# One-hot lookups regrouped into one- and two-table units, with the tail's work buffers placed inside the table staging ring

A Trainium2 kernel in raw Bass, reviewed for correctness before it was run.

## The reference

~~~python
import numpy as np
import jax
import jax.numpy as jnp
def _softmax(x, axis=-1):
    return jax.nn.softmax(x, axis=axis)
def _gelu(x):
    return jax.nn.gelu(x, approximate=True)
def _silu(x):
    return jax.nn.silu(x)
def _sigmoid(x):
    return jax.nn.sigmoid(x)
def _layernorm(x, axis=-1, eps=1e-05):
    m = jnp.mean(x, axis=axis, keepdims=True)
    v = jnp.var(x, axis=axis, keepdims=True)
    return (x - m) / jnp.sqrt(v + eps)
def _scatter_add(tgt, idx, src, axis=0):
    return tgt.at[idx].add(src)
def _segment_sum(src, seg, n):
    return jax.ops.segment_sum(src, seg, n)
kernel_name = 'mk_dlrm_tower_d1_rec_r8_26dd7d'
def setup_inputs(seed: int=0):
    np.random.seed(seed)
    _w = jnp.asarray
    def _rec_inputs():
        import jax
        import jax.numpy as jnp
        _tk = jax.random.key(seed)
        ids = jnp.stack([jax.random.randint(jax.random.fold_in(_tk, 200 + f), (512,), 0, v, jnp.int32) for f, v in enumerate([1250, 1250, 12500, 1000, 1000, 1250, 125000, 1250, 1000, 1250, 1000, 1000, 1250, 12500, 1000, 1250, 12500, 1000, 12500, 1000, 1000, 12500, 12500, 12500, 1000, 1000])], axis=1)
        tbl_0 = 0.05 * jax.random.normal(jax.random.fold_in(_tk, 500 + 0), (1250, 128), jnp.float32)
        tbl_1 = 0.05 * jax.random.normal(jax.random.fold_in(_tk, 500 + 1), (1250, 128), jnp.float32)
        tbl_2 = 0.05 * jax.random.normal(jax.random.fold_in(_tk, 500 + 2), (12500, 128), jnp.float32)
        tbl_3 = 0.05 * jax.random.normal(jax.random.fold_in(_tk, 500 + 3), (1000, 128), jnp.float32)
        tbl_4 = 0.05 * jax.random.normal(jax.random.fold_in(_tk, 500 + 4), (1000, 128), jnp.float32)
        tbl_5 = 0.05 * jax.random.normal(jax.random.fold_in(_tk, 500 + 5), (1250, 128), jnp.float32)
        tbl_6 = 0.05 * jax.random.normal(jax.random.fold_in(_tk, 500 + 6), (125000, 128), jnp.float32)
        tbl_7 = 0.05 * jax.random.normal(jax.random.fold_in(_tk, 500 + 7), (1250, 128), jnp.float32)
        tbl_8 = 0.05 * jax.random.normal(jax.random.fold_in(_tk, 500 + 8), (1000, 128), jnp.float32)
        tbl_9 = 0.05 * jax.random.normal(jax.random.fold_in(_tk, 500 + 9), (1250, 128), jnp.float32)
        tbl_10 = 0.05 * jax.random.normal(jax.random.fold_in(_tk, 500 + 10), (1000, 128), jnp.float32)
        tbl_11 = 0.05 * jax.random.normal(jax.random.fold_in(_tk, 500 + 11), (1000, 128), jnp.float32)
        tbl_12 = 0.05 * jax.random.normal(jax.random.fold_in(_tk, 500 + 12), (1250, 128), jnp.float32)
        tbl_13 = 0.05 * jax.random.normal(jax.random.fold_in(_tk, 500 + 13), (12500, 128), jnp.float32)
        tbl_14 = 0.05 * jax.random.normal(jax.random.fold_in(_tk, 500 + 14), (1000, 128), jnp.float32)
        tbl_15 = 0.05 * jax.random.normal(jax.random.fold_in(_tk, 500 + 15), (1250, 128), jnp.float32)
        tbl_16 = 0.05 * jax.random.normal(jax.random.fold_in(_tk, 500 + 16), (12500, 128), jnp.float32)
        tbl_17 = 0.05 * jax.random.normal(jax.random.fold_in(_tk, 500 + 17), (1000, 128), jnp.float32)
        tbl_18 = 0.05 * jax.random.normal(jax.random.fold_in(_tk, 500 + 18), (12500, 128), jnp.float32)
        tbl_19 = 0.05 * jax.random.normal(jax.random.fold_in(_tk, 500 + 19), (1000, 128), jnp.float32)
        tbl_20 = 0.05 * jax.random.normal(jax.random.fold_in(_tk, 500 + 20), (1000, 128), jnp.float32)
        tbl_21 = 0.05 * jax.random.normal(jax.random.fold_in(_tk, 500 + 21), (12500, 128), jnp.float32)
        tbl_22 = 0.05 * jax.random.normal(jax.random.fold_in(_tk, 500 + 22), (12500, 128), jnp.float32)
        tbl_23 = 0.05 * jax.random.normal(jax.random.fold_in(_tk, 500 + 23), (12500, 128), jnp.float32)
        tbl_24 = 0.05 * jax.random.normal(jax.random.fold_in(_tk, 500 + 24), (1000, 128), jnp.float32)
        tbl_25 = 0.05 * jax.random.normal(jax.random.fold_in(_tk, 500 + 25), (1000, 128), jnp.float32)
        _rk = jax.random.fold_in(_tk, 7)
        r_dense_features = -0.000520686 + 1.00062 * jax.random.normal(jax.random.fold_in(_rk, 101), (512, 128), jnp.float32)
        W_top1 = 0.0405887 * jax.random.normal(jax.random.fold_in(_tk, 801), (607, 512), jnp.float32)
        W_top2 = 0.0441942 * jax.random.normal(jax.random.fold_in(_tk, 802), (512, 256), jnp.float32)
        W_top3 = 0.0625 * jax.random.normal(jax.random.fold_in(_tk, 803), (256, 1), jnp.float32)
        b_top1 = jnp.zeros((512,), jnp.float32)
        b_top2 = jnp.zeros((256,), jnp.float32)
        return (r_dense_features, ids, tbl_0, tbl_1, tbl_2, tbl_3, tbl_4, tbl_5, tbl_6, tbl_7, tbl_8, tbl_9, tbl_10, tbl_11, tbl_12, tbl_13, tbl_14, tbl_15, tbl_16, tbl_17, tbl_18, tbl_19, tbl_20, tbl_21, tbl_22, tbl_23, tbl_24, tbl_25, W_top1, b_top1, W_top2, b_top2, W_top3)
    r_dense_features, ids, tbl_0, tbl_1, tbl_2, tbl_3, tbl_4, tbl_5, tbl_6, tbl_7, tbl_8, tbl_9, tbl_10, tbl_11, tbl_12, tbl_13, tbl_14, tbl_15, tbl_16, tbl_17, tbl_18, tbl_19, tbl_20, tbl_21, tbl_22, tbl_23, tbl_24, tbl_25, W_top1, b_top1, W_top2, b_top2, W_top3 = _rec_inputs()
    def _L0_rec_setup():
        import jax, jax.numpy as jnp
        import numpy as np
        F = 26
        N = F + 1
        _TRIU_I, _TRIU_J = np.triu_indices(N, k=1)
        key = jax.random.key(seed)
        k1, k2 = jax.random.split(key)
        B, D = (2048, 128)
        dense_features = jax.random.normal(k1, (B, D), dtype=jnp.float32)
        sparse_features = jax.random.normal(k2, (B, F, D), dtype=jnp.float32)
        return {'dense_features': dense_features, 'sparse_features': sparse_features}
    _L0_rec_all = _L0_rec_setup()
    _L0_rec_in = {k: v for k, v in _L0_rec_all.items() if k in ()}
    del _L0_rec_all
    return {'r_dense_features': r_dense_features, 'ids': ids, 'tbl_0': tbl_0, 'tbl_1': tbl_1, 'tbl_2': tbl_2, 'tbl_3': tbl_3, 'tbl_4': tbl_4, 'tbl_5': tbl_5, 'tbl_6': tbl_6, 'tbl_7': tbl_7, 'tbl_8': tbl_8, 'tbl_9': tbl_9, 'tbl_10': tbl_10, 'tbl_11': tbl_11, 'tbl_12': tbl_12, 'tbl_13': tbl_13, 'tbl_14': tbl_14, 'tbl_15': tbl_15, 'tbl_16': tbl_16, 'tbl_17': tbl_17, 'tbl_18': tbl_18, 'tbl_19': tbl_19, 'tbl_20': tbl_20, 'tbl_21': tbl_21, 'tbl_22': tbl_22, 'tbl_23': tbl_23, 'tbl_24': tbl_24, 'tbl_25': tbl_25, 'W_top1': W_top1, 'b_top1': b_top1, 'W_top2': W_top2, 'b_top2': b_top2, 'W_top3': W_top3}
def reference(r_dense_features, ids, tbl_0, tbl_1, tbl_2, tbl_3, tbl_4, tbl_5, tbl_6, tbl_7, tbl_8, tbl_9, tbl_10, tbl_11, tbl_12, tbl_13, tbl_14, tbl_15, tbl_16, tbl_17, tbl_18, tbl_19, tbl_20, tbl_21, tbl_22, tbl_23, tbl_24, tbl_25, W_top1, b_top1, W_top2, b_top2, W_top3):
    import jax
    import jax.numpy as jnp
    def _L0_rec_ref(dense_features, sparse_features):
        import jax, jax.numpy as jnp
        import numpy as np
        F = 26
        N = F + 1
        _TRIU_I, _TRIU_J = np.triu_indices(N, k=1)
        combined = jnp.concatenate([dense_features[:, None, :], sparse_features], axis=1)
        interactions = jnp.einsum('bnd,bmd->bnm', combined, combined)
        interactions_flat = interactions[:, _TRIU_I, _TRIU_J]
        return jnp.concatenate([dense_features, interactions_flat], axis=1)
    e = jnp.stack([tbl_0[ids[:, 0]], tbl_1[ids[:, 1]], tbl_2[ids[:, 2]], tbl_3[ids[:, 3]], tbl_4[ids[:, 4]], tbl_5[ids[:, 5]], tbl_6[ids[:, 6]], tbl_7[ids[:, 7]], tbl_8[ids[:, 8]], tbl_9[ids[:, 9]], tbl_10[ids[:, 10]], tbl_11[ids[:, 11]], tbl_12[ids[:, 12]], tbl_13[ids[:, 13]], tbl_14[ids[:, 14]], tbl_15[ids[:, 15]], tbl_16[ids[:, 16]], tbl_17[ids[:, 17]], tbl_18[ids[:, 18]], tbl_19[ids[:, 19]], tbl_20[ids[:, 20]], tbl_21[ids[:, 21]], tbl_22[ids[:, 22]], tbl_23[ids[:, 23]], tbl_24[ids[:, 24]], tbl_25[ids[:, 25]]], axis=1)
    z = _L0_rec_ref(r_dense_features, e)
    z = z.reshape(z.shape[0], -1)
    h = jnp.concatenate([z, r_dense_features], axis=1)
    h = jnp.maximum(h @ W_top1 + b_top1, 0.0)
    h = jnp.maximum(h @ W_top2 + b_top2, 0.0)
    y = h @ W_top3
    return y
_drawn_inputs = setup_inputs
def setup_inputs(seed=0):
    import zlib
    import numpy as np
    out = dict(_drawn_inputs(seed))
    spreads = {'b_top1': (0.0, 0.1), 'b_top2': (0.0, 0.1)}
    factors = {}
    for name, (base, spread) in spreads.items():
        noise = np.random.default_rng([zlib.crc32(name.encode()), seed]).standard_normal(out[name].shape)
        drawn = base * np.exp(spread * noise) if base else spread * noise
        out[name] = jnp.asarray(drawn.astype(out[name].dtype))
    for name, factor in factors.items():
        out[name] = (out[name] * factor).astype(out[name].dtype)
    return out
~~~

## The kernel before

This version passed the check below.

~~~python
from contextlib import ExitStack
import numpy as np
import concourse.bass as bass
from concourse import mybir
ALU = mybir.AluOpType
ACT = mybir.ActivationFunctionType
F32 = mybir.dt.float32
F32R = mybir.dt.float32r
BF16 = mybir.dt.bfloat16
I32 = mybir.dt.int32
I16 = mybir.dt.int16
P = 128
B = 512
D = 128
F = 26
N = F + 1
NPAD = 32
RUN = 4
TILES = B // P
BANK = 512
H1, H2 = 512, 256
M1, M2 = H1 // P, H2 // P
ONEHOT_TABLES = [4, 10, 11, 17, 19, 20, 24, 25, 3, 8, 14, 0, 1, 5, 7]
VP = 125
CHUNKS = [8] * 11 + [10] * 4
CH = max(CHUNKS)
SIZES = sorted(set(CHUNKS))
FIRST_COLUMN = {c: sum(x + 1 for x in SIZES if x < c) for c in SIZES}
ROW_COLUMNS = sum(c + 1 for c in SIZES)
BEFORE_TABLE = [sum(c - 1 for c in CHUNKS[:h]) for h in range(len(CHUNKS))]
VP_A = VP // 16 * 16
NOH = len(ONEHOT_TABLES)
TABLE_RING = 4
WORK_RING = 2
ROWS_RING = 3
GATHERED = [f for f in range(F) if f not in ONEHOT_TABLES]
SOURCES = [f + 1 for f in GATHERED]
GROUP_SIZES = [4, 4, 3]
GROUP_STARTS = [sum(GROUP_SIZES[:i]) for i in range(len(GROUP_SIZES))]
GROUPS = [(t, SOURCES[i:i + k]) for t in range(TILES) for i, k in zip(GROUP_STARTS, GROUP_SIZES)]
assert sum(GROUP_SIZES) == len(SOURCES)
AFTER_LOOKUP = [[], [], [0], [], [1], [2], [], [3], [], [4], [5], [6], [], [7], [8]]
IN_GRAM = [[9], [10]]
BEFORE_GRAM = [[11], [], []]
ORDER = sum(AFTER_LOOKUP, []) + sum(IN_GRAM, []) + sum(BEFORE_GRAM, [])
assert ORDER == list(range(len(GROUPS)))
GROUPS_UP_TO = [sum(t <= tile for t, _ in GROUPS) for tile in range(TILES)]
WARM_UP = 10
HIGH, LOW = PARTS = range(2)
TRI = 3
TRIANGLE = []
_at = 0
for _i in range(0, N, TRI):
    TRIANGLE.append((_i, N - 1 - _i, _at))
    _at += TRI * (N - 1 - _i)
ZC = -(-_at // P)
ZUSED = _at
FIRST_COPIES = sum(at < P for _, _, at in TRIANGLE)
FIRST_ROWS = FIRST_COPIES * TRI
BY_VECTOR = len(TRIANGLE) - 2
def runs(features):
    out = []
    for slot, n in enumerate(features):
        if out and out[-1][1] + out[-1][2] == n:
            out[-1][2] += 1
        else:
            out.append([slot, n, 1])
    return out
def packed_w1(w1):
    first_row = [D + sum(N - 1 - a for a in range(i)) for i in range(N)]
    packed = np.zeros((ZC * P, H1), w1.dtype)
    for i, length, at in TRIANGLE:
        for u in range(TRI):
            left = N - 1 - (i + u)
            packed[at + u * length:at + u * length + left] = w1[first_row[i + u]:first_row[i + u] + left]
    chunks = list(packed.reshape(ZC, P, H1)) + [w1[0:D], w1[w1.shape[0] - D:]]
    return np.ascontiguousarray(np.stack(chunks, axis=1))
def build(nc, dense_by_column, ids, ids_by_table, tables, w1, w2, columns, identity, out):
    with ExitStack() as ctx:
        def sb(name, shape, dt):
            return ctx.enter_context(nc.sbuf_tensor(name, shape, dt))
        def sem(name):
            return ctx.enter_context(nc.semaphore(name))
        ident_sb = sb("ident_sb", [P, P], F32)
        row_id = sb("row_id", [P, ROW_COLUMNS], F32)
        distance = sb("distance", [VP, B], F32)
        first_abs = sb("first_abs", [P, 1], F32)
        ident = ident_sb[:, :]
        zeros = sb("zeros", [P, BANK], BF16)
        ids_sb = sb("ids_sb", [P, TILES, F], I32)
        dense_sb = sb("dense_sb", [D, B], F32)
        rows_sb = sb("rows_sb", [P, ROWS_RING, len(GATHERED), D], F32)
        xt = sb("xt", [P, B // RUN, N, RUN], F32)
        table_sb = sb("table_sb", [VP, TABLE_RING, CH * D], F32)
        parts_sb = [sb(f"part{i}_sb", [VP, WORK_RING, CH * D], F32R) for i in PARTS]
        idrow = sb("idrow", [P, TABLE_RING, B], I16)
        onehot = sb("onehot", [VP, WORK_RING, CH, B], F32R)
        zz = sb("zz", [P, N + 1, NPAD], F32)
        z = sb("z", [P, ZC * P], F32)
        zt = sb("zt", [P, 2, ZC, P], F32)
        h1 = sb("h1", [P, 2, M1, P], F32)
        h2 = sb("h2", [P, TILES, M2, P], F32)
        w1_sb = sb("w1_sb", [P, ZC + 2, H1], F32)
        w1d = sb("w1d", [P, H1], F32)
        w2_sb = sb("w2_sb", [P, M1, H2], F32)
        columns_sb = sb("columns_sb", [P, M1 + 2 * M2], F32)
        b1_sb = columns_sb[:, 0:M1]
        b2_sb = columns_sb[:, M1:M1 + M2]
        w3_sb = columns_sb[:, M1 + M2:M1 + 2 * M2]
        y_sb = sb("y_sb", [P, P], F32)
        def bank(name, banks=1):
            return ctx.enter_context(nc.psum_tensor(name, [P, banks, BANK], F32))
        ps_a = bank("ps_a", 2)
        ps_rows = bank("ps_rows", 2)
        ps_gram = bank("ps_gram", 2)
        ps_z = bank("ps_z")
        ps_h2 = bank("ps_h2")
        SPB = NPAD // 2
        ids_landed = sem("ids_landed")
        ident_landed = sem("ident_landed")
        row_id_ready = sem("row_id_ready")
        dense_landed = sem("dense_landed")
        w1_landed = sem("w1_landed")
        layers_landed = sem("layers_landed")
        idrow_landed = [sem(f"idrow_landed{i}") for i in range(TABLE_RING)]
        table_landed = [sem(f"table_landed{i}") for i in range(TABLE_RING)]
        group_landed = [sem(f"group_landed{g}") for g in range(len(GROUPS))]
        zeros_ready = sem("zeros_ready")
        gram_zeroed = sem("gram_zeroed")
        w1d_summed = sem("w1d_summed")
        onehot_ready = sem("onehot_ready")
        last_onehot_ready = sem("last_onehot_ready")
        dense_copied = sem("dense_copied")
        distance_ready = sem("distance_ready")
        part_ready = [sem(f"part{i}_ready") for i in PARTS]
        lookup_done = sem("lookup_done")
        lookup_copied = sem("lookup_copied")
        group_turned = sem("group_turned")
        group_copied = sem("group_copied")
        gram_done = sem("gram_done")
        blocks_turned = sem("blocks_turned")
        first_chunk_packed = sem("first_chunk_packed")
        triangle_packed = sem("triangle_packed")
        z_turned = sem("z_turned")
        z_copied = sem("z_copied")
        h1_done = sem("h1_done")
        h1_low_ready = sem("h1_low_ready")
        h1_high_ready = sem("h1_high_ready")
        h2_done = sem("h2_done")
        h2_ready = sem("h2_ready")
        y_done = sem("y_done")
        y_copied = sem("y_copied")
        stored = sem("stored")
        def diagonal(i, length):
            flat, step = zz[:, :, :].rearrange("p m n -> p (m n)"), NPAD + 1
            first = i * step + 1
            return flat[:, first:first + TRI * step].rearrange("p (r l) -> p r l", r=TRI)[:, :, 0:length]
        def z_bank(t, c):
            return ps_rows[:, 0, :] if t == TILES - 1 and c == 0 else ps_z[:, 0, :]
        def h2_block(t, m):
            return ps_rows[:, 1, 0:P] if t == TILES - 1 and m == M2 - 1 else ps_h2[:, 0, m * P:(m + 1) * P]
        def y_row(t):
            return ps_h2[NPAD * t:NPAD * t + 1, 0, H2:H2 + P]
        block = ctx.enter_context(nc.Block())
        @block.sync
        def _(sp):
            def load_table(h):
                s, f = h % TABLE_RING, ONEHOT_TABLES[h]
                if h >= TABLE_RING:
                    sp.wait_ge(lookup_done, h - TABLE_RING + 1)
                sp.dma_start(idrow[:, s, :], ids_by_table[h]).then_inc(idrow_landed[s], 16)
                n = CHUNKS[h] * D
                rows = tables[f].rearrange("(p c) d -> p (c d)", c=CHUNKS[h])
                sp.dma_start(table_sb[0:VP_A, s, 0:n], rows[0:VP_A, :]).then_inc(table_landed[s], 16)
                sp.dma_start(table_sb[VP_A:VP, s, 0:n], rows[VP_A:VP, :]).then_inc(table_landed[s], 16)
            sp.dma_start(ids_sb[:, :, :], ids).then_inc(ids_landed, 16)
            for h in range(1, TABLE_RING):
                load_table(h)
            sp.dma_start(dense_sb[:, :], dense_by_column).then_inc(dense_landed, 16)
            sp.dma_start(ident_sb[:, :], identity).then_inc(ident_landed, 16)
            for h in range(TABLE_RING, NOH):
                load_table(h)
            sp.dma_start(w1_sb[:, :, :], w1).then_inc(w1_landed, 16)
            sp.dma_start(w2_sb[:, :, :], w2).then_inc(layers_landed, 16)
            sp.dma_start(columns_sb[:, :], columns).then_inc(layers_landed, 16)
            sp.wait_ge(y_copied, TILES)
            sp.dma_start(out.rearrange("(t p) o -> t (o p)", p=P), y_sb[0:P:NPAD, :]).then_inc(stored, 16)
            sp.wait_ge(stored, 16)
        @block.gpsimd
        def _(pool):
            for c in SIZES:
                first = FIRST_COLUMN[c]
                pool.iota(row_id[:, first:first + c], [[1, c]], base=0, channel_multiplier=c,
                          allow_small_or_imprecise_dtypes=True).then_inc(row_id_ready, 1)
                pool.iota(row_id[:, first + c:first + c + 1], [[1, 1]], base=1 - c, channel_multiplier=-c,
                          allow_small_or_imprecise_dtypes=True).then_inc(row_id_ready, 1)
            pool.wait_ge(ids_landed, 16)
            for g, (t, features) in enumerate(GROUPS):
                if t >= ROWS_RING and t != GROUPS[g - 1][0]:
                    pool.wait_ge(group_turned, GROUPS_UP_TO[t - ROWS_RING])
                for n in features:
                    f = n - 1
                    pool.indirect_dma_start(
                        rows_sb[:, t % ROWS_RING, GATHERED.index(f), :], None, tables[f],
                        bass.IndirectOffsetOnAxis(ids_sb[:, t, f:f + 1], 0),
                    ).then_inc(group_landed[g], 16)
        @block.tensor
        def _(pe):
            def lookup(h):
                w, chunks = h % WORK_RING, CHUNKS[h]
                if h >= 2:
                    pe.wait_ge(lookup_copied, h - 1)
                for part in PARTS:
                    if part == HIGH:
                        pe.wait_ge(part_ready[HIGH], h + 1)
                    for c in range(chunks):
                        if part == LOW and c in (0, chunks // 2):
                            pe.wait_ge(part_ready[LOW], 2 * h + 1 + (c > 0))
                        if part == HIGH and c < chunks - 1:
                            pe.wait_ge(onehot_ready, BEFORE_TABLE[h] + c + 1)
                        elif part == HIGH:
                            pe.wait_ge(last_onehot_ready, h + 1)
                        last = pe.matmul(ps_a[:, h % 2, :], parts_sb[part][:, w, c * D:(c + 1) * D],
                                         onehot[:, w, c, :], start=(part == HIGH and c == 0),
                                         stop=(part == LOW and c == chunks - 1))
                last.then_inc(lookup_done, 1)
            def turn_group(g):
                t, features = GROUPS[g]
                if g >= 2:
                    pe.wait_ge(group_copied, g - 1)
                if g == 0:
                    pe.wait_ge(ident_landed, 16)
                pe.wait_ge(group_landed[g], 16 * len(features))
                for slot, n in enumerate(features):
                    last = pe.transpose(ps_rows[:, g % 2, slot * P:(slot + 1) * P],
                                        rows_sb[:, t % ROWS_RING, GATHERED.index(n - 1), :], ident)
                last.then_inc(group_turned, 1)
            def gram(t, half):
                if half == 0:
                    pe.wait_ge(group_copied, GROUPS_UP_TO[t])
                    pe.wait_ge(lookup_copied, NOH)
                    if t == 0:
                        pe.wait_ge(dense_copied, 1)
                        pe.wait_ge(gram_zeroed, 1)
                    else:
                        pe.wait_ge(blocks_turned, t)
                for s in range(SPB):
                    for j in range(P // NPAD):
                        b = t * P + j * NPAD + half * SPB + s
                        x = xt[:, b // RUN, :, b % RUN]
                        last = pe.matmul(ps_gram[j * NPAD:j * NPAD + N, half, s * N:(s + 1) * N], x, x,
                                         start=True, stop=True)
                if half == 1:
                    last.then_inc(gram_done, 1)
            def turn_z(t, chunks):
                if t < TILES - 1:
                    pe.wait_ge(triangle_packed, t + 1)
                elif 0 in chunks:
                    pe.wait_ge(first_chunk_packed, 1)
                else:
                    pe.wait_ge(triangle_packed, t + 2)
                if t:
                    pe.wait_ge(z_copied, t)
                for c in chunks:
                    last = pe.transpose(z_bank(t, c)[:, c * P:(c + 1) * P], z[:, c * P:(c + 1) * P], ident)
                last.then_inc(z_turned, 1)
            def layer1_dense(t, k):
                if t == 0 and k == 0:
                    pe.wait_ge(w1d_summed, 1)
                    pe.wait_ge(lookup_copied, NOH)
                elif t:
                    pe.wait_ge(h1_high_ready if k else h1_low_ready, t)
                for m in range(2 * k, 2 * k + 2):
                    pe.matmul(ps_a[:, m // 2, (m % 2) * P:(m % 2 + 1) * P], w1d[:, m * P:(m + 1) * P],
                              dense_sb[:, t * P:(t + 1) * P], start=(m % 2 == 0), stop=False, skip_group_check=True)
            def layer1_pairs(t, k, chunks=range(ZC)):
                if k == 0:
                    if t == 0:
                        pe.wait_ge(w1_landed, 16)
                    pe.wait_ge(z_copied, t + 1 + (t == TILES - 1 and ZC - 1 in chunks))
                for m in range(2 * k, 2 * k + 2):
                    for c in chunks:
                        last = pe.matmul(ps_a[:, k, (m % 2) * P:(m % 2 + 1) * P], w1_sb[:, c, m * P:(m + 1) * P],
                                         zt[:, t % 2, c, :], start=False, stop=(c == ZC - 1), skip_group_check=True)
                if ZC - 1 in chunks:
                    last.then_inc(h1_done, 1)
            def layer2(t, half):
                if half == 0:
                    pe.wait_ge(layers_landed, 32)
                    if t:
                        pe.wait_ge(h2_ready, M2 * t)
                    pe.wait_ge(h1_low_ready, t + 1)
                for k in range(1, M1) if half else range(1):
                    if k == M1 // 2:
                        pe.wait_ge(h1_high_ready, t + 1)
                    for m in range(M2):
                        last = pe.matmul(ps_h2[:, 0, m * P:(m + 1) * P], w2_sb[:, k, m * P:(m + 1) * P], h1[:, t % 2, k, :],
                                         start=(k == 0 and m == 0), stop=(k == M1 - 1), skip_group_check=True)
                if half:
                    last.then_inc(h2_done, 1)
            def layer2_last():
                t = TILES - 1
                pe.wait_ge(y_copied, t)
                for half, ready in enumerate((h1_low_ready, h1_high_ready)):
                    pe.wait_ge(ready, t + 1)
                    for m in range(M2):
                        for k in range(half * M1 // 2, (half + 1) * M1 // 2):
                            last = pe.matmul(h2_block(t, m), w2_sb[:, k, m * P:(m + 1) * P], h1[:, t % 2, k, :],
                                             start=(k == 0), stop=(k == M1 - 1))
                        if half:
                            last.then_inc(h2_done, 1)
            def layer3(tiles):
                for k in range(M2):
                    if tiles[-1] == TILES - 1:
                        pe.wait_ge(h2_ready, M2 * (TILES - 1) + k + 1)
                    elif k == 0:
                        pe.wait_ge(h2_ready, M2 * (tiles[-1] + 1))
                    for t in tiles:
                        last = pe.matmul(y_row(t), w3_sb[:, k:k + 1], h2[:, t, k, :],
                                         start=(k == 0), stop=(k == M2 - 1))
                last.then_inc(y_done, 1)
            pe.wait_ge(zeros_ready, 1)
            for _ in range(WARM_UP):
                pe.matmul(ps_z[:, 0, :], zeros[:, 0:P], zeros[:, :], start=True, stop=True)
            for h in range(NOH):
                lookup(h)
                for g in AFTER_LOOKUP[h]:
                    turn_group(g)
            for half in range(2):
                gram(0, half)
                for g in IN_GRAM[half]:
                    turn_group(g)
            layer1_dense(0, 0)
            turn_z(0, range(ZC))
            layer1_dense(0, 1)
            for k in range(2):
                layer1_pairs(0, k)
            for t in range(TILES - 1):
                for g in BEFORE_GRAM[t]:
                    turn_group(g)
                for half in range(2):
                    gram(t + 1, half)
                    layer2(t, half)
                if t < TILES - 2:
                    layer1_dense(t + 1, 0)
                    turn_z(t + 1, range(ZC))
                    layer1_dense(t + 1, 1)
                    for k in range(2):
                        layer1_pairs(t + 1, k)
            t = TILES - 1
            for k in range(2):
                layer1_dense(t, k)
            turn_z(t, range(1))
            layer3(range(TILES - 1))
            layer1_pairs(t, 0, range(1))
            turn_z(t, range(1, ZC))
            layer1_pairs(t, 1, range(1))
            layer1_pairs(t, 0, range(1, ZC))
            layer1_pairs(t, 1, range(1, ZC))
            layer2_last()
            layer3([t])
        @block.vector
        def _(dve):
            dve.memset(zeros[:, :], 0.0).then_inc(zeros_ready, 1)
            dve.memset(ps_gram[:, :, 0:SPB * N], 0.0).then_inc(gram_zeroed, 1)
            dve.wait_ge(row_id_ready, 2 * len(SIZES))
            def prepare_lookup(h):
                s, w = h % TABLE_RING, h % WORK_RING
                dve.wait_ge(idrow_landed[s], 16 * (h // TABLE_RING + 1))
                if h >= WORK_RING:
                    dve.wait_ge(lookup_done, h - WORK_RING + 1)
                first = FIRST_COLUMN[CHUNKS[h]]
                half = CHUNKS[h] // 2
                for c in range(CHUNKS[h] - 1):
                    if c == half:
                        dve.wait_ge(part_ready[HIGH], h + 1)
                        make_low(s, w, slice(0, half * D))
                    dve.tensor_scalar(onehot[:, w, c, :], idrow[0:VP, s, :],
                                      row_id[0:VP, first + c:first + c + 1], None, ALU.is_equal).then_inc(onehot_ready, 1)
                make_low(s, w, slice(half * D, CHUNKS[h] * D))
            def make_low(s, w, columns):
                dve.tensor_tensor(parts_sb[LOW][:, w, columns], table_sb[:, s, columns],
                                  parts_sb[HIGH][:, w, columns].bitcast(F32), ALU.subtract).then_inc(part_ready[LOW], 1)
            for h in range(NOH):
                prepare_lookup(h)
            dve.memset(z[:, ZUSED:], 0.0)
            dve.wait_ge(w1_landed, 16)
            dve.tensor_tensor(w1d[:, :], w1_sb[:, ZC, :], w1_sb[:, ZC + 1, :], ALU.add).then_inc(w1d_summed, 1)
            for t in range(TILES):
                dve.wait_ge(gram_done, t + 1)
                if t:
                    dve.wait_ge(triangle_packed, t)
                blocks = ps_gram[:, :, 0:SPB * N].rearrange("p k (s m) -> p m k s", m=N)
                if t < TILES - 1:
                    dve.transpose(zz[:, 0:N, :], blocks).then_inc(blocks_turned, 1)
                    dve.wait_ge(blocks_turned, t + 1)
                else:
                    dve.transpose(zz[:, 0:FIRST_ROWS, :], blocks[:, 0:FIRST_ROWS]).then_inc(blocks_turned, 1)
                    dve.transpose(zz[:, FIRST_ROWS:N, :], blocks[:, FIRST_ROWS:N]).then_inc(blocks_turned, 1)
                    dve.wait_ge(blocks_turned, t + 2)
                if t:
                    dve.wait_ge(z_turned, t)
                for i, length, at in TRIANGLE if t < TILES - 1 else TRIANGLE[FIRST_COPIES:BY_VECTOR]:
                    last = dve.tensor_copy(
                        z[:, at:at + TRI * length].rearrange("p (r l) -> p r l", r=TRI),
                        diagonal(i, length))
                last.then_inc(triangle_packed, 1)
                dve.wait_ge(h1_done, 2 * (t + 1))
                if t == 0:
                    dve.wait_ge(layers_landed, 32)
                if t >= 2:
                    dve.wait_ge(h2_done, t - 1)
                for m in range(M1 // 2, M1):
                    last = dve.tensor_scalar(h1[:, t % 2, m, :], ps_a[:, 1, (m % 2) * P:(m % 2 + 1) * P],
                                             b1_sb[:, m:m + 1], 0.0, ALU.add, ALU.max)
                last.then_inc(h1_high_ready, 1)
        @block.scalar
        def _(act):
            def round_table(h):
                s, w = h % TABLE_RING, h % WORK_RING
                act.wait_ge(table_landed[s], 32 * (h // TABLE_RING + 1))
                if h >= WORK_RING:
                    act.wait_ge(lookup_done, h - WORK_RING + 1)
                n = CHUNKS[h] * D
                act.copy(parts_sb[HIGH][:, w, 0:n], table_sb[:, s, 0:n]).then_inc(part_ready[HIGH], 1)
            def last_onehot(h):
                s, w = h % TABLE_RING, h % WORK_RING
                negated = FIRST_COLUMN[CHUNKS[h]] + CHUNKS[h]
                act.wait_ge(idrow_landed[s], 16 * (h // TABLE_RING + 1))
                if h:
                    act.wait_ge(last_onehot_ready, h)
                act.activation(distance[:, :], idrow[0:VP, s, :], ACT.Abs, bias=row_id[0:VP, negated:negated + 1]) \
                   .then_inc(distance_ready, 1)
                if h >= WORK_RING:
                    act.wait_ge(lookup_done, h - WORK_RING + 1)
                act.wait_ge(distance_ready, h + 1)
                act.activation(onehot[:, w, CHUNKS[h] - 1, :], distance[:, :], ACT.Relu, bias=1.0, scale=-1.0) \
                   .then_inc(last_onehot_ready, 1)
            def copy_lookup(h):
                act.wait_ge(lookup_done, h + 1)
                act.copy(xt[:, :, ONEHOT_TABLES[h] + 1, :],
                         ps_a[:, h % 2, :].rearrange("p (q r) -> p q r", r=RUN)).then_inc(lookup_copied, 1)
            def copy_group(g):
                t, features = GROUPS[g]
                act.wait_ge(group_turned, g + 1)
                for slot, n, count in runs(features):
                    last = act.copy(
                        xt[:, t * P // RUN:(t + 1) * P // RUN, n:n + count, :].rearrange("p q n r -> p n q r"),
                        ps_rows[:, g % 2, slot * P:(slot + count) * P].rearrange("p (n q r) -> p n q r", n=count, r=RUN))
                last.then_inc(group_copied, 1)
            def pack_triangle(copies, turned, packed):
                act.wait_ge(blocks_turned, turned)
                act.wait_ge(z_turned, TILES - 1)
                for i, length, at in copies:
                    last = act.copy(z[:, at:at + TRI * length].rearrange("p (r l) -> p r l", r=TRI),
                                    diagonal(i, length))
                last.then_inc(packed, 1)
            def copy_z(t, chunks=range(ZC)):
                first, count = chunks[0], len(chunks)
                act.wait_ge(z_turned, t + 1 + (first > 0))
                if t >= 2:
                    act.wait_ge(h1_done, 2 * (t - 1))
                act.copy(zt[:, t % 2, first:first + count, :],
                         z_bank(t, first)[:, first * P:(first + count) * P].rearrange("p (c b) -> p c b", c=count)) \
                   .then_inc(z_copied, 1)
            def relu1_low(t):
                act.wait_ge(h1_done, 2 * t + 1)
                if t == 0:
                    act.wait_ge(layers_landed, 32)
                if t >= 2:
                    act.wait_ge(h2_done, t - 1)
                for m in range(M1 // 2):
                    last = act.activation(h1[:, t % 2, m, :], ps_a[:, 0, m * P:(m + 1) * P], ACT.Relu, bias=b1_sb[:, m:m + 1])
                last.then_inc(h1_low_ready, 1)
            def relu2(t):
                for m in range(M2):
                    act.wait_ge(h2_done, t + 1 + (m if t == TILES - 1 else 0))
                    act.activation(h2[:, t, m, :], h2_block(t, m), ACT.Relu, bias=b2_sb[:, m:m + 1]) \
                       .then_inc(h2_ready, 1)
            def copy_y(t):
                act.wait_ge(y_done, 2 if t == TILES - 1 else 1)
                act.copy(y_sb[NPAD * t:NPAD * t + 1, :], y_row(t)).then_inc(y_copied, 1)
            act.dma_start(idrow[:, 0, :], ids_by_table[0]).then_inc(idrow_landed[0], 16)
            n = CHUNKS[0] * D
            rows = tables[ONEHOT_TABLES[0]].rearrange("(p c) d -> p (c d)", c=CHUNKS[0])
            act.dma_start(table_sb[0:VP_A, 0, 0:n], rows[0:VP_A, :]).then_inc(table_landed[0], 16)
            act.dma_start(table_sb[VP_A:VP, 0, 0:n], rows[VP_A:VP, :]).then_inc(table_landed[0], 16)
            act.wait_ge(zeros_ready, 1)
            act.activation(first_abs[:, :], zeros[:, 0:1], ACT.Abs)
            act.wait_ge(row_id_ready, 2 * len(SIZES))
            for h in range(WORK_RING):
                round_table(h)
                last_onehot(h)
            for h in range(NOH):
                copy_lookup(h)
                if h + WORK_RING < NOH:
                    round_table(h + WORK_RING)
                    last_onehot(h + WORK_RING)
                if h == WORK_RING:
                    act.wait_ge(dense_landed, 16)
                    act.copy(xt[:, :, 0, :], dense_sb[:, :].rearrange("p (q r) -> p q r", r=RUN)).then_inc(dense_copied, 1)
                for g in AFTER_LOOKUP[h]:
                    copy_group(g)
            for g in sum(IN_GRAM, []):
                copy_group(g)
            copy_z(0)
            for t in range(TILES - 1):
                relu1_low(t)
                for g in BEFORE_GRAM[t]:
                    copy_group(g)
                relu2(t)
                if t < TILES - 2:
                    copy_z(t + 1)
            pack_triangle(TRIANGLE[:FIRST_COPIES], TILES, first_chunk_packed)
            copy_z(t + 1, range(1))
            pack_triangle(TRIANGLE[BY_VECTOR:], TILES + 1, triangle_packed)
            copy_z(t + 1, range(1, ZC))
            for t in range(TILES - 1):
                copy_y(t)
            t = TILES - 1
            relu1_low(t)
            relu2(t)
            copy_y(t)
_INPUTS = [f"tbl_{f}" for f in range(F)]
def kernel(**inputs):
    import concourse.bacc as bacc
    from concourse.bass_utils import run_bass_kernel_spmd
    nc = bacc.Bacc("TRN2", target_bir_lowering=False, num_devices=1)
    arrays = {name: np.ascontiguousarray(inputs[name]) for name in _INPUTS}
    arrays["dense_by_column"] = np.ascontiguousarray(np.asarray(inputs["r_dense_features"]).T)
    ids = np.asarray(inputs["ids"])
    by_table = ids.T[ONEHOT_TABLES].astype(np.int16)
    arrays["ids_by_table"] = np.ascontiguousarray(np.broadcast_to(by_table[:, None, :], (NOH, P, B)))
    arrays["ids"] = np.ascontiguousarray(ids.reshape(TILES, P, F).transpose(1, 0, 2))
    arrays["w1"] = packed_w1(np.asarray(inputs["W_top1"]))
    arrays["w2"] = np.ascontiguousarray(np.asarray(inputs["W_top2"]).reshape(M1, P, H2).transpose(1, 0, 2))
    b1, b2, w3 = (np.asarray(inputs[name]) for name in ("b_top1", "b_top2", "W_top3"))
    arrays["columns"] = np.ascontiguousarray(
        np.concatenate([b1.reshape(M1, P).T, b2.reshape(M2, P).T, w3.reshape(M2, P).T], axis=1))
    arrays["identity"] = np.eye(P, dtype=np.float32)
    a = {name: nc.dram_tensor(name, x.shape, mybir.dt.from_np(x.dtype), kind="ExternalInput").ap()
         for name, x in arrays.items()}
    out = nc.dram_tensor("y", (B, 1), F32, kind="ExternalOutput").ap()
    build(nc, a["dense_by_column"], a["ids"], a["ids_by_table"], [a[f"tbl_{f}"] for f in range(F)],
          a["w1"], a["w2"], a["columns"], a["identity"], out)
    result = run_bass_kernel_spmd(nc, [arrays], core_ids=[0])
    return result.results[0]["y"]
~~~

## The change

The change builds the one-hot rows for two small tables in one Vector or Scalar instruction, so the per-instruction fixed cost is paid once per pair. The low-part subtractions are interleaved between the comparisons by a schedule, and a table slot is released once its low part is made instead of when its lookup ends. To pay for the larger one-hot ring, `zz`, `z`, `zt`, `h1` and `h2` become views of the four `table_sb` slots, which are idle after the lookups, and the gathered-row ring shrinks from three to two.

~~~diff
--- before.py
+++ after.py
@@ -26,14 +26,27 @@
 CH = max(CHUNKS)
 SIZES = sorted(set(CHUNKS))
 FIRST_COLUMN = {c: sum(x + 1 for x in SIZES if x < c) for c in SIZES}
 ROW_COLUMNS = sum(c + 1 for c in SIZES)
-BEFORE_TABLE = [sum(c - 1 for c in CHUNKS[:h]) for h in range(len(CHUNKS))]
+UNITS = [[0], [1, 2], [3, 4], [5, 6], [7, 8], [9, 10], [11], [12], [13], [14]]
+UNIT_OF = [u for u, members in enumerate(UNITS) for _ in members]
+COMPARED = [CHUNKS[members[0]] - 1 for members in UNITS]
+BEFORE_UNIT = [sum(COMPARED[:u]) for u in range(len(UNITS))]
+UNIT_RING = 2
+IDROW_RING = 3
+SLOTS = max(CHUNKS[members[0]] * len(members) for members in UNITS)
+assert sum(UNITS, []) == list(range(len(CHUNKS))) and all(len({CHUNKS[h] for h in m}) == 1 for m in UNITS)
+LOW_BEFORE = [{4: [(0, 0)], 7: [(0, 1)]}]
+for _u in range(1, len(UNITS)):
+    _owed = UNITS[_u - 1][-1:] if _u > 1 else []
+    _halves = [(h, half) for h in _owed + UNITS[_u][:-1] for half in range(2)]
+    LOW_BEFORE.append({_c: [_x] for _c, _x in zip((2, 3, 5, 6), _halves)})
+LOW_AT_END = [(UNITS[-1][-1], half) for half in range(2)]
 VP_A = VP // 16 * 16
 NOH = len(ONEHOT_TABLES)
 TABLE_RING = 4
 WORK_RING = 2
-ROWS_RING = 3
+ROWS_RING = 2
 GATHERED = [f for f in range(F) if f not in ONEHOT_TABLES]
 SOURCES = [f + 1 for f in GATHERED]
 GROUP_SIZES = [4, 4, 3]
 GROUP_STARTS = [sum(GROUP_SIZES[:i]) for i in range(len(GROUP_SIZES))]
@@ -82,25 +95,25 @@
         def sem(name):
             return ctx.enter_context(nc.semaphore(name))
         ident_sb = sb("ident_sb", [P, P], F32)
         row_id = sb("row_id", [P, ROW_COLUMNS], F32)
-        distance = sb("distance", [VP, B], F32)
+        distance = sb("distance", [VP, 2, B], F32)
         first_abs = sb("first_abs", [P, 1], F32)
         ident = ident_sb[:, :]
         zeros = sb("zeros", [P, BANK], BF16)
         ids_sb = sb("ids_sb", [P, TILES, F], I32)
         dense_sb = sb("dense_sb", [D, B], F32)
         rows_sb = sb("rows_sb", [P, ROWS_RING, len(GATHERED), D], F32)
         xt = sb("xt", [P, B // RUN, N, RUN], F32)
-        table_sb = sb("table_sb", [VP, TABLE_RING, CH * D], F32)
+        table_sb = sb("table_sb", [P, TABLE_RING, CH * D], F32)
         parts_sb = [sb(f"part{i}_sb", [VP, WORK_RING, CH * D], F32R) for i in PARTS]
-        idrow = sb("idrow", [P, TABLE_RING, B], I16)
-        onehot = sb("onehot", [VP, WORK_RING, CH, B], F32R)
-        zz = sb("zz", [P, N + 1, NPAD], F32)
-        z = sb("z", [P, ZC * P], F32)
-        zt = sb("zt", [P, 2, ZC, P], F32)
-        h1 = sb("h1", [P, 2, M1, P], F32)
-        h2 = sb("h2", [P, TILES, M2, P], F32)
+        idrow = sb("idrow", [P, IDROW_RING, 2, B], I16)
+        onehot = sb("onehot", [VP, UNIT_RING, SLOTS, B], F32R)
+        zz = table_sb[:, 0, 0:(N + 1) * NPAD].rearrange("p (m n) -> p m n", n=NPAD)
+        z = table_sb[:, 1, 0:ZC * P]
+        zt = table_sb[:, 1, ZC * P:3 * ZC * P].rearrange("p (t c b) -> p t c b", t=2, c=ZC)
+        h1 = table_sb[:, 2, 0:2 * H1].rearrange("p (t m b) -> p t m b", t=2, m=M1)
+        h2 = table_sb[:, 3, 0:TILES * H2].rearrange("p (t m b) -> p t m b", t=TILES, m=M2)
         w1_sb = sb("w1_sb", [P, ZC + 2, H1], F32)
         w1d = sb("w1d", [P, H1], F32)
         w2_sb = sb("w2_sb", [P, M1, H2], F32)
         columns_sb = sb("columns_sb", [P, M1 + 2 * M2], F32)
@@ -121,9 +134,9 @@
         row_id_ready = sem("row_id_ready")
         dense_landed = sem("dense_landed")
         w1_landed = sem("w1_landed")
         layers_landed = sem("layers_landed")
-        idrow_landed = [sem(f"idrow_landed{i}") for i in range(TABLE_RING)]
+        idrow_landed = [sem(f"idrow_landed{i}") for i in range(IDROW_RING)]
         table_landed = [sem(f"table_landed{i}") for i in range(TABLE_RING)]
         group_landed = [sem(f"group_landed{g}") for g in range(len(GROUPS))]
         zeros_ready = sem("zeros_ready")
         gram_zeroed = sem("gram_zeroed")
@@ -150,8 +163,13 @@
         h2_ready = sem("h2_ready")
         y_done = sem("y_done")
         y_copied = sem("y_copied")
         stored = sem("stored")
+        def unit_onehot(u, c):
+            members = UNITS[u]
+            chunks = CHUNKS[members[0]]
+            slots = onehot[:, u % UNIT_RING, 0:len(members) * chunks, :]
+            return slots.rearrange("p (i c) b -> p i c b", c=chunks)[:, :, c, :]
         def diagonal(i, length):
             flat, step = zz[:, :, :].rearrange("p m n -> p (m n)"), NPAD + 1
             first = i * step + 1
             return flat[:, first:first + TRI * step].rearrange("p (r l) -> p r l", r=TRI)[:, :, 0:length]
@@ -160,16 +178,24 @@
         def h2_block(t, m):
             return ps_rows[:, 1, 0:P] if t == TILES - 1 and m == M2 - 1 else ps_h2[:, 0, m * P:(m + 1) * P]
         def y_row(t):
             return ps_h2[NPAD * t:NPAD * t + 1, 0, H2:H2 + P]
+        def load_ids(queue, u):
+            first, n = UNITS[u][0], len(UNITS[u])
+            queue.dma_start(idrow[:, u % IDROW_RING, 0:n, :], ids_by_table[:, first:first + n, :]) \
+                 .then_inc(idrow_landed[u % IDROW_RING], 16)
         block = ctx.enter_context(nc.Block())
         @block.sync
         def _(sp):
             def load_table(h):
                 s, f = h % TABLE_RING, ONEHOT_TABLES[h]
+                u = UNIT_OF[h]
+                if h == UNITS[u][0]:
+                    if u >= IDROW_RING:
+                        sp.wait_ge(lookup_done, UNITS[u - IDROW_RING][-1] + 1)
+                    load_ids(sp, u)
                 if h >= TABLE_RING:
-                    sp.wait_ge(lookup_done, h - TABLE_RING + 1)
-                sp.dma_start(idrow[:, s, :], ids_by_table[h]).then_inc(idrow_landed[s], 16)
+                    sp.wait_ge(part_ready[LOW], 2 * (h - TABLE_RING + 1))
                 n = CHUNKS[h] * D
                 rows = tables[f].rearrange("(p c) d -> p (c d)", c=CHUNKS[h])
                 sp.dma_start(table_sb[0:VP_A, s, 0:n], rows[0:VP_A, :]).then_inc(table_landed[s], 16)
                 sp.dma_start(table_sb[VP_A:VP, s, 0:n], rows[VP_A:VP, :]).then_inc(table_landed[s], 16)
@@ -206,9 +232,10 @@
                     ).then_inc(group_landed[g], 16)
         @block.tensor
         def _(pe):
             def lookup(h):
-                w, chunks = h % WORK_RING, CHUNKS[h]
+                w, chunks, u = h % WORK_RING, CHUNKS[h], UNIT_OF[h]
+                member = h - UNITS[u][0]
                 if h >= 2:
                     pe.wait_ge(lookup_copied, h - 1)
                 for part in PARTS:
                     if part == HIGH:
@@ -216,13 +243,13 @@
                     for c in range(chunks):
                         if part == LOW and c in (0, chunks // 2):
                             pe.wait_ge(part_ready[LOW], 2 * h + 1 + (c > 0))
                         if part == HIGH and c < chunks - 1:
-                            pe.wait_ge(onehot_ready, BEFORE_TABLE[h] + c + 1)
+                            pe.wait_ge(onehot_ready, BEFORE_UNIT[u] + c + 1)
                         elif part == HIGH:
-                            pe.wait_ge(last_onehot_ready, h + 1)
+                            pe.wait_ge(last_onehot_ready, u + 1)
                         last = pe.matmul(ps_a[:, h % 2, :], parts_sb[part][:, w, c * D:(c + 1) * D],
-                                         onehot[:, w, c, :], start=(part == HIGH and c == 0),
+                                         unit_onehot(u, c)[:, member, :], start=(part == HIGH and c == 0),
                                          stop=(part == LOW and c == chunks - 1))
                 last.then_inc(lookup_done, 1)
             def turn_group(g):
                 t, features = GROUPS[g]
@@ -363,27 +390,33 @@
         def _(dve):
             dve.memset(zeros[:, :], 0.0).then_inc(zeros_ready, 1)
             dve.memset(ps_gram[:, :, 0:SPB * N], 0.0).then_inc(gram_zeroed, 1)
             dve.wait_ge(row_id_ready, 2 * len(SIZES))
-            def prepare_lookup(h):
-                s, w = h % TABLE_RING, h % WORK_RING
-                dve.wait_ge(idrow_landed[s], 16 * (h // TABLE_RING + 1))
-                if h >= WORK_RING:
-                    dve.wait_ge(lookup_done, h - WORK_RING + 1)
-                first = FIRST_COLUMN[CHUNKS[h]]
-                half = CHUNKS[h] // 2
-                for c in range(CHUNKS[h] - 1):
-                    if c == half:
-                        dve.wait_ge(part_ready[HIGH], h + 1)
-                        make_low(s, w, slice(0, half * D))
-                    dve.tensor_scalar(onehot[:, w, c, :], idrow[0:VP, s, :],
+            def compare(u):
+                members, w = UNITS[u], u % IDROW_RING
+                n = len(members)
+                dve.wait_ge(idrow_landed[w], 16 * (u // IDROW_RING + 1))
+                if u >= UNIT_RING:
+                    dve.wait_ge(lookup_done, UNITS[u - UNIT_RING][-1] + 1)
+                first = FIRST_COLUMN[CHUNKS[members[0]]]
+                for c in range(COMPARED[u]):
+                    for h, half in LOW_BEFORE[u].get(c, []):
+                        make_low(h, half)
+                    dve.tensor_scalar(unit_onehot(u, c), idrow[0:VP, w, 0:n, :],
                                       row_id[0:VP, first + c:first + c + 1], None, ALU.is_equal).then_inc(onehot_ready, 1)
-                make_low(s, w, slice(half * D, CHUNKS[h] * D))
-            def make_low(s, w, columns):
-                dve.tensor_tensor(parts_sb[LOW][:, w, columns], table_sb[:, s, columns],
+                for h, half in LOW_BEFORE[u].get(COMPARED[u], []):
+                    make_low(h, half)
+            def make_low(h, half):
+                s, w, middle = h % TABLE_RING, h % WORK_RING, CHUNKS[h] // 2 * D
+                columns = slice(middle, CHUNKS[h] * D) if half else slice(0, middle)
+                if half == 0:
+                    dve.wait_ge(part_ready[HIGH], h + 1)
+                dve.tensor_tensor(parts_sb[LOW][:, w, columns], table_sb[0:VP, s, columns],
                                   parts_sb[HIGH][:, w, columns].bitcast(F32), ALU.subtract).then_inc(part_ready[LOW], 1)
-            for h in range(NOH):
-                prepare_lookup(h)
+            for u in range(len(UNITS)):
+                compare(u)
+            for h, half in LOW_AT_END:
+                make_low(h, half)
             dve.memset(z[:, ZUSED:], 0.0)
             dve.wait_ge(w1_landed, 16)
             dve.tensor_tensor(w1d[:, :], w1_sb[:, ZC, :], w1_sb[:, ZC + 1, :], ALU.add).then_inc(w1d_summed, 1)
             for t in range(TILES):
@@ -421,21 +454,22 @@
                 act.wait_ge(table_landed[s], 32 * (h // TABLE_RING + 1))
                 if h >= WORK_RING:
                     act.wait_ge(lookup_done, h - WORK_RING + 1)
                 n = CHUNKS[h] * D
-                act.copy(parts_sb[HIGH][:, w, 0:n], table_sb[:, s, 0:n]).then_inc(part_ready[HIGH], 1)
-            def last_onehot(h):
-                s, w = h % TABLE_RING, h % WORK_RING
-                negated = FIRST_COLUMN[CHUNKS[h]] + CHUNKS[h]
-                act.wait_ge(idrow_landed[s], 16 * (h // TABLE_RING + 1))
-                if h:
-                    act.wait_ge(last_onehot_ready, h)
-                act.activation(distance[:, :], idrow[0:VP, s, :], ACT.Abs, bias=row_id[0:VP, negated:negated + 1]) \
+                act.copy(parts_sb[HIGH][:, w, 0:n], table_sb[0:VP, s, 0:n]).then_inc(part_ready[HIGH], 1)
+            def last_onehot(u):
+                members, w = UNITS[u], u % IDROW_RING
+                n, chunks = len(members), CHUNKS[members[0]]
+                negated = FIRST_COLUMN[chunks] + chunks
+                act.wait_ge(idrow_landed[w], 16 * (u // IDROW_RING + 1))
+                if u:
+                    act.wait_ge(last_onehot_ready, u)
+                act.activation(distance[:, 0:n, :], idrow[0:VP, w, 0:n, :], ACT.Abs, bias=row_id[0:VP, negated:negated + 1]) \
                    .then_inc(distance_ready, 1)
-                if h >= WORK_RING:
-                    act.wait_ge(lookup_done, h - WORK_RING + 1)
-                act.wait_ge(distance_ready, h + 1)
-                act.activation(onehot[:, w, CHUNKS[h] - 1, :], distance[:, :], ACT.Relu, bias=1.0, scale=-1.0) \
+                if u >= UNIT_RING:
+                    act.wait_ge(lookup_done, UNITS[u - UNIT_RING][-1] + 1)
+                act.wait_ge(distance_ready, u + 1)
+                act.activation(unit_onehot(u, chunks - 1), distance[:, 0:n, :], ACT.Relu, bias=1.0, scale=-1.0) \
                    .then_inc(last_onehot_ready, 1)
             def copy_lookup(h):
                 act.wait_ge(lookup_done, h + 1)
                 act.copy(xt[:, :, ONEHOT_TABLES[h] + 1, :],
@@ -479,9 +513,9 @@
                        .then_inc(h2_ready, 1)
             def copy_y(t):
                 act.wait_ge(y_done, 2 if t == TILES - 1 else 1)
                 act.copy(y_sb[NPAD * t:NPAD * t + 1, :], y_row(t)).then_inc(y_copied, 1)
-            act.dma_start(idrow[:, 0, :], ids_by_table[0]).then_inc(idrow_landed[0], 16)
+            load_ids(act, 0)
             n = CHUNKS[0] * D
             rows = tables[ONEHOT_TABLES[0]].rearrange("(p c) d -> p (c d)", c=CHUNKS[0])
             act.dma_start(table_sb[0:VP_A, 0, 0:n], rows[0:VP_A, :]).then_inc(table_landed[0], 16)
             act.dma_start(table_sb[VP_A:VP, 0, 0:n], rows[VP_A:VP, :]).then_inc(table_landed[0], 16)
@@ -489,14 +523,16 @@
             act.activation(first_abs[:, :], zeros[:, 0:1], ACT.Abs)
             act.wait_ge(row_id_ready, 2 * len(SIZES))
             for h in range(WORK_RING):
                 round_table(h)
-                last_onehot(h)
+                last_onehot(UNIT_OF[h])
             for h in range(NOH):
                 copy_lookup(h)
                 if h + WORK_RING < NOH:
                     round_table(h + WORK_RING)
-                    last_onehot(h + WORK_RING)
+                u = UNIT_OF[h]
+                if h == UNITS[u][-1] and u + UNIT_RING < len(UNITS):
+                    last_onehot(u + UNIT_RING)
                 if h == WORK_RING:
                     act.wait_ge(dense_landed, 16)
                     act.copy(xt[:, :, 0, :], dense_sb[:, :].rearrange("p (q r) -> p q r", r=RUN)).then_inc(dense_copied, 1)
                 for g in AFTER_LOOKUP[h]:
@@ -529,9 +565,9 @@
     arrays = {name: np.ascontiguousarray(inputs[name]) for name in _INPUTS}
     arrays["dense_by_column"] = np.ascontiguousarray(np.asarray(inputs["r_dense_features"]).T)
     ids = np.asarray(inputs["ids"])
     by_table = ids.T[ONEHOT_TABLES].astype(np.int16)
-    arrays["ids_by_table"] = np.ascontiguousarray(np.broadcast_to(by_table[:, None, :], (NOH, P, B)))
+    arrays["ids_by_table"] = np.ascontiguousarray(np.broadcast_to(by_table[None, :, :], (P, NOH, B)))
     arrays["ids"] = np.ascontiguousarray(ids.reshape(TILES, P, F).transpose(1, 0, 2))
     arrays["w1"] = packed_w1(np.asarray(inputs["W_top1"]))
     arrays["w2"] = np.ascontiguousarray(np.asarray(inputs["W_top2"]).reshape(M1, P, H2).transpose(1, 0, 2))
     b1, b2, w3 = (np.asarray(inputs[name]) for name in ("b_top1", "b_top2", "W_top3"))
~~~

## The check

The check is the build for the chip, then a run in the instruction-level simulator with its race detector on. The run must end, and the outputs must be finite and agree with the reference within bounds. The ways it can end:

A. it passes
B. a data race: two accesses to the same memory (SBUF, PSUM or DRAM) that nothing orders, a PSUM bank conflict among them
C. a semaphore race: a wait that different increments can meet, or an increment or clear that is not ordered with a wait and can change what the wait sees
D. deadlock or hang: instructions wait on each other for ever, whether the build finds the cycle, the simulator stops, or the run times out
E. NaN or inf turns up in an output or on the way
F. wrong values: finite, but they differ from the reference by more than the check allows
G. a read of memory that was never written or still holds another tile's data, or an access out of bounds
H. the build refuses the kernel: no space, an operand or instruction that the hardware rules do not allow, or a check of the builder such as low-precision accumulation
I. the chip stops the program with an error

## The review, before the run

**Space and shapes.** `SLOTS` is 16, so `onehot` takes 64 KiB per partition. All SBUF tensors sum to about 204,300 bytes, under the roughly 208 KiB that is usable. The views fit a 1280-column slot: `zz` 896, `z` 0:384 with `zt` 384:1152, `h1` 1024, `h2` 1024. `ids_by_table` is now `(P, NOH, B)` and matches `idrow[:, w, 0:n, :]`. `unit_onehot` yields `[125, n, 512]` for writers and `[125, 512]` per member for the matmul. Safe.

**Low-part schedule.** Unit 0 makes table 0 and unit 1 makes table 1. Units 2 to 5 make (2,3), (4,5), (6,7), (8,9). Units 6 to 9 make 10, 11, 12, 13, and `LOW_AT_END` makes 14. The order is strictly 0 to 14, so `part_ready[LOW]` reaches 30 and PE's `2 * h + 1 + (c > 0)` is sound. `parts_sb[LOW]` reuse is covered through `part_ready[HIGH] >= h + 1`, because `round_table(h)` waited for lookup h-2.

**One-hot counts.** `COMPARED` is 7 for six units and 9 for four, matching `BEFORE_UNIT[u] + c + 1`. Scalar issues `last_onehot` for units 0 and 1, then 2 to 9 after tables 0, 2, 4, 6, 8, 10, 11, 12. All ten are present. Both writers wait for the last lookup of unit u-2 before reusing a ring half.

**Loads.** `idrow_landed` waits are 16, 32, 48 per slot, and 64 as well on slot 0. Reloading waits for the last lookup of unit u-3, which covers both readers. A table slot reloads after `part_ready[LOW] >= 2 * (h - 3)`, which also implies the Scalar read finished. `ROWS_RING` 2 waits for `group_turned` 3 and 6. Safe.

**Deadlock.** In each `compare(u)` of units 2 to 5, the second table's `make_low` needs `round_table`, which needs a lookup whose low part was made in the previous unit. For example, `make_low(5)` needs lookup 3, and `make_low(3)` ran in `compare(2)`. `compare(7)` needs lookup 10, and its low part is made in `compare(6)`. No cycle found.

**Aliasing.** The writes of `zz`, `zt`, `h1`, `h2` and the triangle copies into `z` all follow a gram. The gram waits `lookup_copied >= 15`, so every table read is finished and ordered.

One write does not follow the gram: `dve.memset(z[:, ZUSED:], 0.0)`, issued right after `LOW_AT_END`. It now covers `table_sb[:, 1, 378:384]`. Slot 1 last holds table 13, and `make_low(13, 0)` reads its columns 0:640 on Vector. That call runs before comparison 2 of `compare(9)`.

After it, Vector waits only for `part_ready[HIGH] >= 15`. `round_table(14)` depends on lookup 12 and on the table load, and that load needs `part_ready[LOW] >= 22`. Neither implies that `part_ready[LOW]` reached 27, the increment of `make_low(13, 0)`. No semaphore path therefore runs from that read to the memset. Only Vector program order separates them.

Before the change `z` was its own tensor, so this line had no earlier reader. Elsewhere the kernel guards the same pattern explicitly. `act.wait_ge(last_onehot_ready, u)` precedes the rewrite of `distance`, and `dve.wait_ge(triangle_packed, t)` precedes the rewrite of `zz`. Both are write-after-read on one engine.

The Trainium skill's page on VectorE perf modes says that the drain between Vector instructions is not a data-visibility fence. It measures read-after-write, so this weaker hazard may be accepted. In-order streaming would also give right values here. The unguarded PE rewrites of `ps_z` in the warm-up show some tolerance, but only for PE. The outcome turns on whether the detector demands a semaphore. The Scalar read of slot 1 and its DMA are ordered by `part_ready[HIGH] >= 14`.

**Numerics and initialisation.** Partitions 125 to 127 of the staging slots are never read as table data, and `zz` row 27 is not read. Arithmetic is unchanged.

Least trusted place: the `z` memset over slot 1.

A 0.42, B 0.49, C 0.01, D 0.02, E 0.01, F 0.01, G 0.01, H 0.03, I 0.00

Forecast: B

## The result

The version failed with a data race.

~~~text
RaceCondition: Single-core race (core 0)
WRITE(table_sb) without proper synchronization with prior op READ(table_sb) which is DVE instruction #100, but this WRITE is only synchronized with DVE instructions through #91.
Prior Instruction I-1594 : DVE TensorTensor wait:S[part0_ready]>=14 out=[dt.float32r@part1_sb_set+1280:[[2560, 125], [1, 640]]] in=[dt.float32@table_sb_set+1280:[[5120, 125], [1, 640]], dt.float32@part0_sb_set+1280:[[2560, 125], [1, 640]]] op=AluOpType.subtract  update:S[part1_ready]++1
Current Instruction I-1606 : DVE Memset out=[dt.float32@table_sb_set+1658:[[5120, 128], [1, 6]]] mode=Const constant=0 
~~~

## The repair

A later version passed the same check. Against the failing version:

~~~diff
--- before.py
+++ after.py
@@ -416,6 +416,7 @@
                 compare(u)
             for h, half in LOW_AT_END:
                 make_low(h, half)
+            dve.wait_ge(part_ready[LOW], 2 * NOH)
             dve.memset(z[:, ZUSED:], 0.0)
             dve.wait_ge(w1_landed, 16)
             dve.tensor_tensor(w1d[:, :], w1_sb[:, ZC, :], w1_sb[:, ZC + 1, :], ALU.add).then_inc(w1d_summed, 1)
~~~

## Why

The fault comes from two places that meet. The change makes `z` a view, `z = table_sb[:, 1, 0:ZC * P]`, and leaves `dve.memset(z[:, ZUSED:], 0.0)` where it stood. Before the change `z` was a tensor of its own, so nothing had touched those bytes when the memset ran. Now they belong to table slot 1, and the memset carries no wait for that slot's last reader.

**The bytes.** `ZUSED` is 3 * (26+23+20+17+14+11+8+5+2) = 378 and `ZC * P` is 384. The memset therefore writes six columns starting at 1280 + 378 = 1658 in `table_sb`, which is the offset in the message. Slot 1 last holds table 13, since 13 % 4 = 1. `make_low(13, 0)` reads columns 0:640 of that slot, because `CHUNKS[13] // 2 * D` is 640. That is the prior instruction: offset 1280, 640 columns, with a wait on `part0_ready` of 14. The second half of table 13 reads 640:1280 and does not overlap.

**The count of 100.** Vector issues two memsets. Units 0 to 8 then give 42 + 27 = 69 comparisons and 26 subtractions (tables 0 to 12), which reaches 97. In `compare(9)`, comparisons 0 and 1 are #98 and #99, and `make_low(13, 0)` is #100. Ten more Vector operations follow, and the memset comes next.

**The count of 91.** After #100 the only wait Vector makes is `part_ready[HIGH]` of 15, in `make_low(14, 0)`. `round_table(14)` produces that value after `act.wait_ge(lookup_done, h - WORK_RING + 1)`, which is 13, so after lookup 12. Lookup 12 waited for `part_ready[LOW]` of 2 * 12 + 2 = 26, the increment of `make_low(12, 1)`. `compare(8)` begins at #87, and that subtraction is its fifth operation, #91. The wait at the start of `compare(9)`, `lookup_done` of 13, gives the same point.

The read at #100 makes the 27th increment of `part_ready[LOW]`, one past what the memset can infer. Only Vector program order stands between them, and the detector does not accept that here.

**The repair.** The single added line, `dve.wait_ge(part_ready[LOW], 2 * NOH)`, waits for 30. Vector alone increments this semaphore, once per `make_low`, and 15 tables of two halves give 30. The wait therefore holds the memset until every subtraction, #100 among them, has completed.

This orders the two accesses, so it is a cure and not a silencing. It cannot deadlock on its own account, because all 30 increments belong to earlier instructions of the same queue. A wait for 27 would be enough for this pair by the same arithmetic; not run. The diff has no unrelated line.

**What is left open.** The failing run stopped at this pair, so it says nothing of later ones. The repaired version passed, so no other alias of the ring raised an error there. No run shows whether the memset would ever have damaged the data.

## On a chip

Harm is unlikely but not settled by anything run: ten Vector operations separate the read from the memset. The Trainium skill's VectorE perf-modes page denies that the drain makes a read-after-write safe, yet reports that one intervening Vector operation removed the staleness it measured; it gives no measurement of a write after a read. No chip run is shown.

## The review in hindsight

The review named the right pair and the right letter. The deciding step was to ask of each new view whether its first write follows a gram, and to find that `dve.memset(z[:, ZUSED:], 0.0)` does not. It then traced the last wait back through `round_table(14)` to lookup 12 and saw that this cannot imply 27, the increment of `make_low(13, 0)`. The tool's #91 is exactly that limit, count 26.

It left the outcome nearly even, with "The outcome turns on whether the detector demands a semaphore." The code it had already quoted was stronger evidence than that: the passing version waits on its own engine's semaphore before rewriting `distance` and `zz`, both of them writes after reads. The PE warm-up rewrites of `ps_z`, which it weighed on the other side, are PE's and not Vector's, so they say little about this case.

## What to carry to other kernels

When a tensor becomes a view of another buffer, list every write to it, initialising memsets included, and find the last reader of those exact bytes on each engine in the old role. Follow the writer's latest waits back to a count on each engine, and compare it with the count that the last reader there signals. Program order on one engine did not satisfy the race detector for a Vector write after a Vector read; a wait on the reader's own semaphore did.
